# A change to a kernel

A Trainium2 kernel in raw Bass. Each change is traced through the code before it is run; then its result is given, and at the end why.

## The inputs

The reference program's inputs, by name, type and shape:

~~~text
L0_attn_x: float32 [4, 1024, 256]
L0_attn_W_DQ: float32 [256, 64]
L0_attn_W_UQ: float32 [64, 256]
L0_attn_W_QR: float32 [64, 128]
L0_attn_W_DKV: float32 [256, 64]
L0_attn_W_UK: float32 [64, 256]
L0_attn_W_UV: float32 [64, 256]
L0_attn_W_KR: float32 [256, 8]
L0_attn_W_O: float32 [256, 256]
L0_ffn_Wg: float32 [256, 8]
L0_ffn_W1: float32 [8, 256, 512]
L0_ffn_b1: float32 [8, 512]
L0_ffn_W2: float32 [8, 512, 256]
L0_ffn_b2: float32 [8, 256]
~~~

## The kernel

This version passes the check below. Parts that the changes do not touch are left out, as marked.

~~~python
from contextlib import ExitStack
import concourse.bass as bass
import numpy as np
from concourse import mybir
ALU = mybir.AluOpType
ACT = mybir.ActivationFunctionType
AX = mybir.AxisListType
F32 = mybir.dt.float32
I32 = mybir.dt.int32
U32 = mybir.dt.uint32
P = 128
B, S, D = 4, 1024, 256
HEADS, DH, DR, LAT = 16, 16, 8, 64
QUAD = 32
GROUPS = HEADS // 4
TILES = S // P
CHUNK = 512
CHUNKS = S // CHUNK
DT = D // P
QUARTER = S // 4
WEIGHT_LOADS = 8 + 2
E, TOPK, HID = 8, 2, 512
FT = HID // P
# ... lines 24 to 28 left out
TOKENS = B * S
REGION = TOKENS + P
SPARE = E * REGION
# ... lines 32 to 56 stand in the diff
         for kt in range(4 * c + 4) for hp in range(2)]
NU = len(UNITS)
PER_G = NU // GROUPS
C0 = 8
LAG = 6
S_SLOTS, P_SLOTS = 3, LAG + 2
def offset_in_chunk(c, kt):
    return max(0, kt - 4 * c) * P
def is_diag(u):
    _, c, kt, _ = UNITS[u]
# ... lines 67 to 106 left out
SCORES_AT, PROJ_RING_AT, HOLDER = score_ring()
# ... lines 108 to 110 left out
JOBS = {"proj": 8, "ot": 8, "at": 4, "wo": 4, "x1t": 4, "lg": 4, "rk": 1, "x_t": 4, "c_t": 2,
# ... lines 112 to 134 left out
    first, at = {}, 0
    for kind, n in sequence:
        first[kind, n] = at
# ... lines 138 to 150 left out
        self.n, self.reg, self.start, self.per, self.at = 0, None, 0, 0, 0
# ... lines 152 to 157 left out
        self.reg, self.start, self.per, self.at = reg, start, per, self.n
# ... lines 159 to 161 left out
def layer(nc, x, w_dq, w_uq, w_qr, w_dkv, w_uk, w_uv, w_kr, w_o, wg, w1, b1, w2, b2,
          c_ident, c_sel, c_rope, c_rope_q, c_tri, c_iota, out):
    ctx = ExitStack()
    with ctx:
        def sem(name):
            return ctx.enter_context(nc.semaphore(name))
        psum_scope = ExitStack()
        def psum(name, shape, where=None):
# ... lines 170 to 173 left out
        def sb(name, shape, dt=F32, where=None):
            return (where or keep).enter_context(nc.sbuf_tensor(name, shape, dt))
        ident = sb("ident", [P, P])
# ... lines 177 to 179 left out
        table = sb("table", [P, 2, MOE_TILES], I32)
        tile_expert = sb("tile_expert", [P, MOE_TILES])
        tail_row = sb("tail_row", [P, E], I32)
# ... lines 183 to 189 stand in the diff
        row_gate = sb("row_gate", [P, MOE_TILES])
        dest = sb("dest", [P, Y_SLOTS, 1], U32)
        dummy = sb("padding_rows", [P, Y_SLOTS, 1])
# ... lines 193 to 196 left out
        shift = sb("shift", [P, PIECES, PIECE, 1])
# ... lines 198 to 203 left out
        s_z0 = [sem(f"first_rows_loaded{m}") for m in range(4)]
        s_z = sem("z_loaded")
        s_scat = sem("x1_scattered")
        s_zero = sem("weights_zeroed")
        s_pool0 = sem("constants_set")
        s_setup = sem("weights_padded")
        s_qk = sem("scores_ready")
# ... lines 211 to 213 left out
        s_pv = sem("pv_done")
        s_acc = sem("acc_evacuated")
        ready = {k: sem(f"{k}_in_psum") for k in JOBS}
        taken = {k: sem(f"{k}_taken") for k in JOBS}
# ... lines 218 to 225 left out
        s_w = sem("expert_weights_loaded")
        tails_ready, tables_ready = sem("tail_rows_ready"), sem("tile_tables_ready")
# ... lines 228 to 235 stand in the diff
        s_y_ps, s_y = sem("expert_out_in_psum"), sem("expert_out_ready")
        s_gate = sem("expert_out_weighed")
        s_yst = [sem(f"expert_out_stored{i}") for i in range(Y_SLOTS)]
        s_dest = sem("destinations_ready")
        c_dest = sem("destination_chain")
        s_in = [sem(f"piece_loaded{i}") for i in range(PIECES)]
        s_sum = sem("piece_summed")
# ... lines 243 to 245 left out
        s_shift = sem("final_shift_ready")
        s_o = sem("out_ready")
        s_ost = sem("out_stored")
        c_fp = sem("final_pool_chain")
# ... lines 250 to 299 stand in the diff
        NT, NTHR = MOE_TILES, TOKENS // P
        EXPERT, READ = range(2)
# ... lines 302 to 308 left out
        stats = sb("stats", [P, TILES, 6], where=A)
        mv = sb("mv", [P, TILES, 2], where=A)
        rstd = sb("rstd", [P, TILES, 1], where=A)
# ... lines 312 to 315 left out
        topf = sb("topf", [P, TILES, E], where=A)
# ... lines 317 to 337 left out
        def banks_for_proj(b, n, sequence):
            if sequence is None:
                slot = PROJ_RING_AT[b, n] % S_SLOTS
# ... lines 341 to 343 left out
        x_tiles = x.rearrange("b (n t p) d -> (b n) p t d", t=2, p=P)
        x_batch = x.rearrange("b (t p) d -> b p t d", p=P)
# ... lines 346 to 348 left out
        w1_experts = w1.rearrange("e (t p) n -> e p t n", p=P)
        ps_x, ps_h, ps_y = ([scores[:, k, i, :] for i in range(2)] for k in range(3))
        with nc.Block() as block:
# ... lines 352 to 358 stand in the diff
                    sp.dma_start(x_in[:, m % 2], x_tiles[b * 4 + m]).then_inc(s_xin[m % 2], 16)
                def body(b, nxt):
                    if b >= 2:
# ... lines 362 to 368 stand in the diff
                    if nxt:
# ... lines 370 to 372 left out
                sp.dma_start(wup[0:LAT, :, :, 0:DH].rearrange("p g j d -> p (g j) d"),
                             w_uq.rearrange("k (h d) -> k h d", d=DH)).then_inc(s_up, 16)
# ... lines 375 to 387 left out
                    sp.dma_start(w2_sb[:, e], w2[e].rearrange("(t p) n -> p t n", p=P)).then_inc(s_w, 16)
# ... lines 389 to 409 stand in the diff
                        sp.wait_ge(s_xsT_ps, n - R_SLOTS + 1)
# ... lines 411 to 425 stand in the diff
                        sp.nop(nofuse=True)
                    sp.dma_start(total[:, i], pieces_in[0][i]).then_inc(s_in[i], 16)
                    sp.dma_start(others[i % RING], pieces_in[1][i]).then_inc(s_in[i], 16)
                def piece_out(i):
                    sp.wait_ge(s_o, PIECE * (i + 1))
                    sp.nop(nofuse=True)
                    sp.dma_start(out_pieces[i], total[:, i]).then_inc(s_ost, 16)
                def all_stored(tiles):
# ... lines 434 to 456 stand in the diff
                all_stored(MOE_TILES)
                for i in range(OLD_PIECES, PIECES):
# ... lines 459 to 461 left out
                sp.wait_ge(s_ost, PIECES * 16)
                sp.wait_ge(s_w, 16 * WEIGHT_LOADS)
            @block.tensor
            def _(pe):
# ... lines 466 to 478 left out
                def job(kind, n, b, sequence=None):
# ... lines 480 to 483 left out
                    elif kind == "proj":
                        first = banks_before(sequence)[kind, n]
# ... lines 486 to 495 left out
                    else:
                        key = -1 if sequence is None else banks_before(sequence)[kind, n] % (2 * S_SLOTS)
                        if key in last:
# ... lines 499 to 505 stand in the diff
                            pe.wait_ge(s_xin[n % 2], (b * 2 + n // 2 - 1) * 16)
                        for dt in range(DT):
# ... lines 508 to 550 left out
                    elif kind == "wo":
                        pe.wait_ge(taken["at"], b * 4 + n + 1)
                        for t in range(2):
                            for dt in range(DT):
                                mm = nc.tensor.matmul(misc[:, t * D:(t + 1) * D],
                                                      attn_t[:, n % 2, dt, t * P:(t + 1) * P], wo[:, dt, :],
                                                      start=dt == 0, stop=dt == DT - 1)
                    elif kind == "x1t":
                        pe.wait_ge(s_x1, b * 8 + 2 * n + 2)
# ... lines 560 to 566 stand in the diff
                        pe.wait_ge(taken["x1t"], b * 4 + n + 2)
                        for m in range(2):
                            for dt in range(DT):
                                to = QUAD * (2 * m + dt)
# ... lines 571 to 592 left out
                def qk(b, u):
                    g, c, kt, _ = UNITS[u]
                    o = offset_in_chunk(c, kt)
                    if u % PER_G in (0, C0):
                        pe.wait_ge(taken["proj"], (b * GROUPS + g) * 4 + 2 * c + 2)
                    slots_free(SCORES_AT[b, u], 2)
# ... lines 599 to 606 stand in the diff
                    g, c, kt, hp = UNITS[u]
                    o = offset_in_chunk(c, kt)
                    if g == 0:
                        pe.wait_ge(taken["v"], b * 4 + kt // 2 + 1)
# ... lines 611 to 614 left out
                    else:
# ... lines 616 to 622 stand in the diff
                def body(b, late, nxt):
                    for u in range(0, NU, 2):
# ... lines 625 to 661 left out
                def rows_t(n, first=False):
                    slot, held = n % 2, n % R_SLOTS
# ... lines 664 to 666 left out
                    for dt in range(DT):
                        mm = nc.tensor.transpose(ps_x[slot][:, dt * P:(dt + 1) * P],
                                                 xs[held][:, dt * P:(dt + 1) * P], ident[:])
                    mm.then_inc(s_xsT_ps, 1)
# ... lines 671 to 684 stand in the diff
                    slot = n % 2
                    e = pe.value_load(table[0:1, EXPERT, bass.ds(n, 1)], min_val=0, max_val=E - 1)
# ... lines 687 to 715 left out
            def _(act):
# ... lines 717 to 724 left out
                def evac(kind, n, b, sequence=None):
# ... lines 726 to 728 left out
                    if kind == "x_t":
                        if not (isinstance(b, int) and b == 0):
                            act.wait_ge(ready["kr"], b * 3)
                        to = x_t[:, :, n * 2 * P:(n + 1) * 2 * P]
                    elif kind == "c_t":
                        if not (isinstance(b, int) and b == 0):
                            act.wait_ge(ready["proj"], b * 8)
                            act.wait_ge(ready["v"], b * 4)
                        nc.scalar.copy(latent[:, n * CHUNK:(n + 1) * CHUNK], misc).then_inc(taken[kind], 1)
                        return
# ... lines 739 to 747 stand in the diff
                            act.wait_ge(ready["wo"], b * 4 + n - 1)
                        else:
                            act.wait_ge(ready["ot"], b * 8 + 7)
                        to = attn_t[:, n % 2, :, :]
                    elif kind == "x1t":
                        if n >= 2:
                            act.wait_ge(ready["lg"], b * 4 + 1)
                        to = attn_t[:, n % 2, :, :]
                    nc.scalar.copy(to, m2).then_inc(taken[kind], 1)
                def acc_out(b, n):
                    units = PER_G * (n // 2) + (C0 if n % 2 == 0 else PER_G)
                    act.wait_ge(s_pv, (b * NU + units) // 2)
                    if b * 8 + n >= 2:
                        act.wait_ge(ready["ot"], b * 8 + n - 1)
                    nc.scalar.copy(o_t[:, n % 2, :], acc[:]).then_inc(s_acc, 1)
                def router_exp(b, h=None):
# ... lines 764 to 780 stand in the diff
                            acc_out(b, 2 * (u // PER_G))
                        if u % PER_G == LAG - 1:
                            if u >= PER_G:
# ... lines 784 to 789 left out
                        if b == 0 and u - 1 in FIRST_V:
# ... lines 791 to 798 stand in the diff
                                evac(kind, n, b - 1)
                            if kind in NEXT and nxt:
                                evac(kind, n, b + 1)
                act.dma_start(ident[:], c_ident).then_inc(s_first, 16)
                act.dma_start(wdown[:, :, 0:LAT], w_dq.rearrange("(t p) n -> p t n", p=P)).then_inc(s_first, 16)
                act.dma_start(wdown[:, :, LAT:P], w_dkv.rearrange("(t p) n -> p t n", p=P)).then_inc(s_first, 16)
# ... lines 805 to 814 left out
                def rows_out(n, slot, first=False):
                    act.wait_ge(s_xsT_ps, n + 1)
                    if not first:
                        act.wait_ge(s_h_ps, n - 1)
                    nc.scalar.copy(xs_t[:, slot].rearrange("p t n -> p (t n)"), ps_x[slot][:, 0:D]).then_inc(s_xsT, 1)
                def relu_out(n, slot, first=False):
                    act.wait_ge(s_h_ps, n + 1)
                    if not first:
# ... lines 823 to 841 stand in the diff
                for kind, n in TAIL:
# ... lines 843 to 858 left out
            def _(dve):
                main, late_t = Tally(), Tally()
                def evac(kind, n, b, sequence=None):
# ... lines 862 to 865 left out
                    if kind == "kr" and n == 0:
                        nc.vector.tensor_tensor(kr_part[:], misc[:, 0:QUARTER], rope_q[:], ALU.mult
                                                ).then_inc(taken[kind], 1)
                    elif kind == "kr":
                        nc.vector.tensor_copy(kr[:, (n - 1) * CHUNK:n * CHUNK], misc).then_inc(taken[kind], 1)
                    elif kind == "proj":
                        g, c = n // 2, n % 2
                        q_bank, k_bank = banks_for_proj(b, n, sequence)
# ... lines 874 to 883 stand in the diff
                        m4 = misc.rearrange("p (i j r) -> p i j r", i=4, j=4)
                        if not (isinstance(b, int) and b == 0):
                            dve.wait_ge(ready["at"], (b - 1) * 4 + 2 * c + 2)
                        nc.vector.reciprocal(recip[:], m4[:, :, :, DH]).then_inc(c_main, 1)
# ... lines 888 to 891 left out
                        ).then_inc(taken[kind], 1)
                    elif kind == "wo":
                        if b == 0:
# ... lines 895 to 905 stand in the diff
                        for t in range(2 * n, 2 * n + 2):
                            nc.vector.bn_aggr(mv[:, t, :], stats[:, t, :]).then_inc(s_stat, 1)
                    elif kind == "lg" and n % 2 == 0:
                        nc.vector.tensor_copy(lg_t[:], misc[:, 0:2 * P]).then_inc(taken[kind], 1)
                    elif kind == "lg":
                        by = misc[:, 0:2 * P].rearrange("p (t m a q) -> p t m a q", t=2, m=2, a=DT)
                        to = lg[:, 2 * n - 2:2 * n + 2, :].rearrange("p (m t) e -> p t m e", m=2)
# ... lines 913 to 920 left out
                def step(ins):
                    ins.then_inc(c_late, 1)
                    dve.wait_ge(c_late, late_t.next())
# ... lines 924 to 964 left out
                def positions(b, h=None):
                    ts, tiles = span(h), tiles_of(h)
# ... lines 967 to 972 left out
                def send_off(b, h=None):
                    ts = span(h)
                    step(nc.vector.tensor_scalar(token[:, ts], token[:, ts], float(S), None, ALU.add))
# ... lines 976 to 985 stand in the diff
                        step(nc.vector.tensor_copy(load[:, 0, :], load[:, TILES, :]))
# ... lines 987 to 993 stand in the diff
                    o = offset_in_chunk(c, kt)
# ... lines 995 to 1011 stand in the diff
                            ahead, n = PROJ_JOBS[u - 1]
                            if b + ahead < B:
                                evac("proj", n, b + ahead)
# ... lines 1015 to 1036 left out
                        if late and u == POS_AT + 3:
                            send_off(b - 1)
# ... lines 1039 to 1046 stand in the diff
                plan_steps = Tally()
                def plan_step(ins):
# ... lines 1049 to 1164 left out
                def expert_out(n):
                    dve.wait_ge(s_y_ps, n + 1)
                    e = dve.value_load(table[0:1, EXPERT, bass.ds(n, 1)], min_val=0, max_val=E - 1)
                    nc.vector.tensor_tensor(y_raw[:, n % 2, :], ps_y[n % 2][:, 0:D], b2_sb[:, e, :], ALU.add).then_inc(s_y, 1)
                    dve.wait_ge(c_dest, 3 * n + 3)
                    dve.nop(nofuse=True)
                    dve.wait_ge(s_y, n + 1)
# ... lines 1172 to 1181 stand in the diff
                        nc.vector.bn_stats(fst[:, i, t, :], total[:, i, t, :]).then_inc(s_bn, 1)
                    dve.wait_ge(s_bn, (i + 1) * PIECE)
                    dve.nop(nofuse=True)
                    for t in range(PIECE):
                        nc.vector.bn_aggr(fmv[:, i, t, :], fst[:, i, t, :]).then_inc(s_st, 1)
                def shift_of(k, lo, hi):
                    dve.wait_ge(s_rs, k + 1)
                    dve.nop(nofuse=True)
                    nc.vector.scalar_tensor_tensor(shift[:, lo:hi], fmv[:, lo:hi, :, 0:1], -1.0, frs[:, lo:hi],
                                                   ALU.mult, ALU.mult).then_inc(s_shift, 1)
# ... lines 1192 to 1203 stand in the diff
                dve.wait_ge(s_w, 16 * WEIGHT_LOADS)
                for slot in range(Y_SLOTS):
                    nc.vector.tensor_scalar(dummy[:, slot], lane, float(slot * P), None, ALU.add).then_inc(c_main, 1)
                    v = main.next()
                dve.wait_ge(c_main, v)
                for kind, n in TAIL:
# ... lines 1210 to 1224 left out
                        plan_stage(n, True)
                    elif kind == "tile":
# ... lines 1227 to 1237 stand in the diff
                def mask(b, u):
                    _, c, kt, _ = UNITS[u]
                    o = offset_in_chunk(c, kt)
                    pool.wait_ge(s_clip, b * NU + u + 1)
# ... lines 1242 to 1245 left out
                def rstd_of(b, h=None):
                    ts = span(h)
# ... lines 1248 to 1252 left out
                def scatter(b, n, h=None):
                    k, t = n % 2, n // 2
                    if t == tiles_of(h)[0] and k == 0:
                        pool.wait_ge(s_posr, part(b, h))
                        pool.wait_ge(s_x1, part(b, h, TILES))
# ... lines 1258 to 1264 stand in the diff
                            rstd_of(b - 1)
                        if late and u in SCATTER_AT:
                            scatter(b - 1, SCATTER_AT.index(u))
                        if is_diag(u):
                            mask(b, u)
# ... lines 1270 to 1279 stand in the diff
                    slot = n % Y_SLOTS
# ... lines 1281 to 1294 left out
                def turn(n):
                    send_rows(n - 1)
# ... lines 1297 to 1306 stand in the diff
                nc.gpsimd.memset(fexpo[:], -0.5).then_inc(c_fp, 1)
                chained.next()
                for kind, n in TAIL:
                    if kind == "norm":
                        rstd_of(B - 1, n)
                    elif kind == "tile" and n >= 1:
# ... lines 1313 to 1319 stand in the diff
def constants():
    ident = np.eye(P, dtype=np.float32)
    sel = np.zeros((P, 4, P), np.float32)
    for d in range(DR):
        for j in range(4):
            for half in range(2):
                for q in range(4):
                    to = QUAD * j + DH + DR * half + d
# ... lines 1328 to 1331 left out
    rope = np.ones((P, S), np.float32)
# ... lines 1333 to 1336 left out
    rope_q = np.concatenate([rope[0:QUAD, j * QUARTER:(j + 1) * QUARTER] for j in range(4)])
# ... lines 1338 to 1345 left out
def kernel(**inputs):
# ... lines 1347 to 1351 left out
    for name, a in given.items():
        arrays[f"in_{name}_dram"] = a
        args.append(nc.dram_tensor(f"in_{name}_dram", a.shape, mybir.dt.from_np(a.dtype), kind="ExternalInput").ap())
# ... lines 1355 to 1358 left out
~~~

## The check

Each version is built for the chip and then run in the instruction-level simulator with its race detector on. The run must end, and the outputs must be finite and agree with the reference within bounds. A version can fail by a data race, a semaphore race, a deadlock, NaN or inf, wrong values, a read of memory that it has not written, or a refusal by the build. The simulator fills memory that was never written with NaN and refuses most reads of bytes that still belong to an earlier tile. The race detector takes semaphore waits and drains, with what follows from them, as order. Queue order serves between TensorE's matmuls and transposes, except in the row-tile case below; on another engine it does not order a compute instruction's write after an earlier compute instruction's read, whatever the distance. It also counts as data races, when nothing orders them, two engines on one PSUM bank and 32-partition quadrant, reads included; two matmuls from different row tiles of one tiling mode into one bank and quadrant; and two Pool instructions in which different Q7 cores both read or both write the same 16 partitions, the cores being counted from each operand's start partition. A wait on an engine's compute instruction covers its earlier compute instructions. Most reads of SBUF or PSUM bytes last written under another tensor's name are refused, padding included.

## Change 1, to the kernel above

~~~diff
--- before.py
+++ after.py
@@ -32,25 +32,21 @@
 MOE_TILES = (TOKENS * TOPK + E * (P - 1)) // P
 SECOND = ((B - 1) * S * TOPK - E * (P - 1) + P - 1) // P
 THIRD = SECOND + ((B - 1) * S * TOPK - SECOND * P + E * (P - 1)) // P
-R_SLOTS, Y_SLOTS, W1_SLOTS = 6, 4, 3
+R_SLOTS, Y_SLOTS, W1_SLOTS, W1_AHEAD = 6, 4, 12, 8
 TAIL_TILES = 24
 TAILS_AT = 20
 PIECE, PIECES = 2, TOKENS // (2 * P)
-OLD_PIECES, RING, GROUP = 3 * (TOKENS // (2 * P)) // 4, 8, 3
-LOADS_AT = {THIRD + 7: range(0, 4), THIRD + 8: range(4, 8), THIRD + 11: range(8, OLD_PIECES)}
-def for_pieces(first):
-    at = {}
-    for i in range(OLD_PIECES):
-        at.setdefault(THIRD + first + 2 * (i // GROUP) + (i % GROUP > 0), []).append(i)
-    return at
-SUMS_AT, STATS_AT = for_pieces(3), for_pieces(4)
-RSTDS_AT = {THIRD + 6 + 2 * k: k for k in range(OLD_PIECES // GROUP)}
-SHIFTS_AT = {THIRD + 8 + 2 * k: k for k in range(OLD_PIECES // GROUP)}
-OUT_AT = {THIRD + 9 + i: i for i in range(MOE_TILES - THIRD - 9)}
-LAST_BEHIND = OLD_PIECES - 2
-W1_COPIES_AT = (3 * 24 + 16, 3 * 24 + 18)
+OLD_PIECES, RING, GROUP = 3 * (TOKENS // (2 * P)) // 4, 8, 2
+EARLY = 8
+LOADS_AT = [THIRD + 7 + 3 * i // 4 for i in range(OLD_PIECES)]
+STATS_AT = {THIRD + 5 + i + i // 3: i for i in range(EARLY)}
+RSTDS_AT = {THIRD + 7 + i + i // 3: i // GROUP for i in range(1, EARLY, GROUP)}
+SHIFTS_AT = {THIRD + 9 + i + i // 3: i // GROUP for i in range(1, EARLY, GROUP)}
+OUT_AT = {THIRD + 10: 0, THIRD + 11: 1, THIRD + 13: 2, THIRD + 14: 3, THIRD + 15: 4}
+LAST_BEHIND = EARLY
+def shifts(i):
+    return i // GROUP if i < EARLY else EARLY // GROUP + i - EARLY
 ROW = D + 4
-HOME = TILES * HEADS * 17
 DUMMY = 4 * P
 ROWS_OUT = DUMMY + TOKENS
 UNITS = [(g, c, kt, hp) for g in range(GROUPS) for c in range(CHUNKS)
@@ -183,7 +179,7 @@
         w2_sb = sb("w2_sb", [P, E, FT, D])
         b1_rows = sb("b1_rows", [E * FT, P])
         b2_sb = sb("b2_sb", [P, E, D])
-        w1_sb = sb("w1_sb", [P, W1_SLOTS, DT, HID])
+        w1_sb = sb("w1_sb", [P, 4, DT * HID])
         b1_t = sb("b1_t", [P, E * FT])
         mine = sb("mine", [P, 2, 1])
         destf = sb("destf", [P, MOE_TILES])
@@ -228,8 +224,7 @@
         tails_zero = sem("region_tails_zeroed")
         c_tab = sem("table_chain")
         s_xs = [sem(f"rows_loaded{i}") for i in range(R_SLOTS)]
-        s_w1 = sem("up_weights_loaded")
-        s_copied = [sem(f"up_weights_copied{i}") for i in range(DT)]
+        s_w1 = [sem(f"up_weights_loaded{i}") for i in range(W1_SLOTS)]
         s_bias_ps, s_bias = sem("bias_t_in_psum"), sem("bias_t_ready")
         s_xsT_ps, s_xsT = sem("rows_t_in_psum"), sem("rows_t_ready")
         s_h_ps, s_hT = sem("hidden_t_in_psum"), sem("hidden_t_ready")
@@ -250,50 +245,47 @@
         c_main, c_late, c_pool = sem("dve_chain"), sem("dve_chain_late"), sem("pool_chain")
         attn_scope = ExitStack()
         A = attn_scope
-        homes = sb("homes", [P, 4 * HOME + P], where=A)
-        def home(region, at, *shape):
-            view = homes[:, region * HOME + at:region * HOME + at + int(np.prod(shape))]
-            if len(shape) == 1:
-                return view
-            if len(shape) == 2:
-                return view.rearrange("p (a b) -> p a b", a=shape[0])
-            return view.rearrange("p (a b c) -> p a b c", a=shape[0], b=shape[1])
-        w1_all = homes[:, 0:4 * HOME].rearrange("p (e k) -> p e k", e=E)[:, :, 0:DT * HID]
-        v_aug = [home(0, 0, TILES, HEADS, DH + 1), sb("values_odd", [P, TILES, HEADS, DH + 1], where=A)]
-        x_t = home(1, 0, DT, S)
-        heads = [home(2, 0, 2, S), sb("heads_odd", [P, 2, S], where=A)]
-        rope = home(3, 0, S)
-        rope_q = home(3, S, QUARTER)
-        sel = home(3, S + QUARTER, 4, P)
-        wuv = home(3, S + QUARTER + 4 * P, D)
-        wdown = home(3, S + QUARTER + 4 * P + D, DT, P)
+        heads = sb("heads", [P, 2, 2, S], where=A)
+        x_t = sb("x_t", [P, DT, S], where=A)
+        wdown = sb("wdown", [P, DT, P], where=A)
         wup = sb("wup", [P, GROUPS, 4, QUAD], where=A)
         wkr = sb("wkr", [P, DT, QUAD], where=A)
+        wuv = sb("wuv", [P, D], where=A)
         wo = sb("wo", [P, DT, D], where=A)
         wgate = sb("wgate", [P, DT, QUAD], where=A)
         lg_t = sb("lg_t", [P, 2 * P], where=A)
+        sel = sb("sel", [P, 4, P], where=A)
         tri = sb("tri", [P, 2, P], where=A)
+        rope = sb("rope", [P, S], where=A)
+        rope_q = sb("rope_q", [P, QUARTER], where=A)
         x_in = sb("x_in", [P, 2, 2, D], where=A)
         latent = sb("latent", [P, S], where=A)
         kr_part = sb("kr_part", [P, QUARTER], where=A)
         kr = sb("kr", [P, S], where=A)
+        v_aug = sb("v_aug", [P, 2, TILES, HEADS, DH + 1], where=A)
         p_sb = sb("p_sb", [P, P_SLOTS, 2, CHUNK], where=A)
         o_t = sb("o_t", [P, 2, CHUNK], where=A)
         recip = sb("recip", [P, 4, 4], where=A)
         attn = sb("attn", [P, TILES, D], where=A)
         attn_t = sb("attn_t", [P, 2, DT, 2 * P], where=A)
-        z = [sb(f"z{i}", [P, TILES, ROW], where=A) for i in range(2)]
+        z = sb("z", [P, 2, TILES, ROW], where=A)
         token = sb("token", [P, TILES, 1], where=A)
         gate_all = sb("gate_all", [P, TOPK, TILES], where=A)
         total = p_sb[:].rearrange("p a b (t d) -> p (a b) t d", d=D)
-        others = [half[:].rearrange("p t d -> p (t d)")[:, i * PIECE * D:(i + 1) * PIECE * D]
-                  .rearrange("p (t d) -> p t d", d=D) for half in z for i in range(RING // 2)]
-        late = heads[1][:].rearrange("p k n -> p (k n)")
-        h_t = late[:, 0:2 * HID].rearrange("p (i f n) -> p i f n", i=2, f=FT)
-        xs_t = late[:, 2 * HID:2 * HID + 2 * D].rearrange("p (i t n) -> p i t n", i=2, t=DT)
-        y_raw = late[:, 2 * HID + 2 * D:].rearrange("p (i n) -> p i n", i=2)
+        others = [half[:, i * PIECE * D:(i + 1) * PIECE * D].rearrange("p (t d) -> p t d", d=D)
+                  for half in (z[:, 1].rearrange("p t d -> p (t d)"), attn[:].rearrange("p t d -> p (t d)"))
+                  for i in range(RING // 2)]
+        x_t_flat = x_t[:].rearrange("p t n -> p (t n)")
+        h_t = x_t_flat[:, 0:2 * HID].rearrange("p (i f n) -> p i f n", i=2, f=FT)
+        xs_t = x_t_flat[:, 2 * HID:2 * HID + 2 * D].rearrange("p (i t n) -> p i t n", i=2, t=DT)
+        y_raw = x_t_flat[:, 2 * HID + 2 * D:].rearrange("p (i n) -> p i n", i=2)
         y = x_in[:].rearrange("p i t n -> p (i t) n")
-        xs = [row[:, i * ROW:(i + 1) * ROW] for row in (kr, latent) for i in range(R_SLOTS // 2)]
+        xs = [home[:, i * ROW:(i + 1) * ROW] for home in (kr, latent) for i in range(R_SLOTS // 2)]
+        w1_homes = [w1_sb[:, i] for i in range(4)]
+        w1_homes += [home[:, 0].rearrange(order)[:, i * DT * HID:(i + 1) * DT * HID]
+                     for home, order in ((v_aug, "p t h d -> p (t h d)"), (z, "p t d -> p (t d)")) for i in range(2)]
+        w1_homes += [heads[:, i, k] for i in range(2) for k in range(2)]
+        w1_t = [home.rearrange("p (t n) -> p t n", t=DT) for home in w1_homes]
         def piece(at, *shape):
             view = plan[:, at:at + int(np.prod(shape))]
             return view if len(shape) == 1 else view.rearrange("p (a b) -> p a b", a=shape[0])
@@ -352,7 +344,7 @@
             @block.sync
             def _(sp):
                 for m in range(4):
-                    sp.dma_start(z[0][:, 2 * m:2 * m + 2, 0:D], x_tiles[m]).then_inc(s_z0[m], 16)
+                    sp.dma_start(z[:, 0, 2 * m:2 * m + 2, 0:D], x_tiles[m]).then_inc(s_z0[m], 16)
                 def x_in_load(b, m):
                     sp.wait_ge(ready["x_t"], b * 4 + m - 1)
                     sp.nop(nofuse=True)
@@ -362,7 +354,7 @@
                         sp.wait_ge(s_scat, 256 * (b - 1))
                     sp.nop(nofuse=True)
                     if b >= 1:
-                        sp.dma_start(z[b % 2][:, :, 0:D], x_batch[b]).then_inc(s_z, 16)
+                        sp.dma_start(z[:, b % 2, :, 0:D], x_batch[b]).then_inc(s_z, 16)
                     if nxt:
                         x_in_load(b + 1, 0)
                         x_in_load(b + 1, 1)
@@ -389,21 +381,6 @@
                 sp.dma_start(b2_sb[:], b2.partition_broadcast(P)).then_inc(s_w, 16)
                 for b in range(1, B):
                     body(b, b < B - 1)
-                def load_up(e):
-                    sp.nop(nofuse=True)
-                    sp.dma_start(w1_all[:, e].rearrange("p (t n) -> p t n", t=DT), w1_experts[e]).then_inc(s_w1, 16)
-                sp.wait_ge(ready["c_t"], 2 * B)
-                sp.wait_ge(ready["kr"], 3 * (B - 1) + 1)
-                load_up(2)
-                load_up(3)
-                sp.wait_ge(s_pv, (B - 1) * (NU // 2))
-                load_up(0)
-                load_up(1)
-                sp.wait_ge(taken["proj"], 16 * B)
-                sp.wait_ge(taken["kr"], 3 * B)
-                sp.wait_ge(ready["v"], 4 * B)
-                load_up(6)
-                load_up(7)
                 def load_rows(n, slot, first=False):
                     row = sp.value_load(table[0:1, READ, bass.ds(n, 1)], min_val=0, max_val=SPARE)
                     if not first:
@@ -411,15 +388,30 @@
                         sp.wait_ge(s_gate, n - R_SLOTS + 1)
                     sp.nop(nofuse=True)
                     sp.dma_start(xs[slot], xs_d[bass.ds(row, P), :]).then_inc(s_xs[slot], 16)
+                def load_up(n, slot, first=False):
+                    e = sp.value_load(table[0:1, EXPERT, bass.ds(n, 1)], min_val=0, max_val=E - 1)
+                    if not first:
+                        sp.wait_ge(s_h_ps, n - W1_SLOTS + 1)
+                    sp.nop(nofuse=True)
+                    sp.dma_start(w1_t[slot], w1_experts[bass.ds(e, 1)].rearrange("o p t n -> p (o t) n")
+                                 ).then_inc(s_w1[slot], 16)
                 sp.wait_ge(s_zero_rows, 1)
                 sp.dma_start(xs_d[SPARE:SPARE + P, :], zero_rows).then_inc(s_spare, 16)
-                sp.wait_ge(s_qk, (B - 1) * NU + 3 * PER_G)
-                load_up(4)
-                load_up(5)
                 sp.wait_ge(tables_ready, 1)
                 sp.wait_ge(s_scat, 256 * (B - 1))
-                for n in range(R_SLOTS):
+                load_rows(0, 0, True)
+                load_up(0, 0, True)
+                load_rows(1, 1, True)
+                for n in range(1, 4):
+                    load_up(n, n, True)
+                for n in range(2, R_SLOTS):
                     load_rows(n, n, True)
+                sp.wait_ge(s_pv, (B - 1) * (NU // 2))
+                for n in range(4, 8):
+                    load_up(n, n, True)
+                sp.wait_ge(s_qk, B * NU)
+                for n in range(8, W1_SLOTS):
+                    load_up(n, n, True)
                 def piece_in(i):
                     if i >= RING:
                         sp.wait_ge(s_sum, i - RING + 1)
@@ -434,23 +426,27 @@
                     for slot in range(Y_SLOTS):
                         sp.wait_ge(s_yst[slot], 16 * len(range(slot, tiles, Y_SLOTS)))
                     sp.nop(nofuse=True)
-                for n in range(R_SLOTS, MOE_TILES):
+                for n in range(4, MOE_TILES):
+                    if n + W1_AHEAD == SECOND:
+                        sp.wait_ge(tables_ready, 2)
                     if n == SECOND:
-                        sp.wait_ge(tables_ready, 2)
                         sp.wait_ge(tails_zero, 16 * E)
                         sp.wait_ge(s_spare, 16)
                         sp.wait_ge(s_scat, 256 * B)
-                    load_rows(n, n % R_SLOTS)
+                    if n >= R_SLOTS:
+                        load_rows(n, n % R_SLOTS)
+                    if W1_SLOTS <= n + W1_AHEAD < MOE_TILES:
+                        load_up(n + W1_AHEAD, (n + W1_AHEAD) % W1_SLOTS)
                     if TAILS_AT <= n < TAILS_AT + E:
                         if n == TAILS_AT:
                             sp.wait_ge(tails_ready, 1)
                         e = n - TAILS_AT
                         row = sp.value_load(tail_row[0:1, e:e + 1], min_val=0, max_val=SPARE - P)
                         sp.dma_start(xs_d[bass.ds(row, P), :], zero_rows).then_inc(tails_zero, 16)
-                    if n in LOADS_AT:
-                        if n == THIRD + 7:
-                            all_stored(THIRD)
-                        for i in LOADS_AT[n]:
+                    if n == LOADS_AT[0]:
+                        all_stored(THIRD)
+                    for i in range(OLD_PIECES):
+                        if n == LOADS_AT[i]:
                             piece_in(i)
                 for i in range(LAST_BEHIND):
                     piece_out(i)
@@ -499,7 +495,7 @@
                             pe.wait_ge(*last[key])
                         last[key] = taken[kind], b * JOBS[kind] + n + 1
                     if kind == "x_t":
-                        rows = z[0][:, 2 * n:2 * n + 2] if b == 0 else x_in[:, n % 2]
+                        rows = z[:, 0, 2 * n:2 * n + 2] if b == 0 else x_in[:, n % 2]
                         if b == 0:
                             pe.wait_ge(s_z0[n], 16)
                         else:
@@ -560,7 +556,7 @@
                         for dt in range(DT):
                             for t in range(2):
                                 mm = nc.tensor.transpose(misc[:, (dt * 2 + t) * P:(dt * 2 + t + 1) * P],
-                                                         z[b % 2][:, 2 * n + t, dt * P:(dt + 1) * P], ident[:])
+                                                         z[:, b % 2, 2 * n + t, dt * P:(dt + 1) * P], ident[:])
                     elif kind == "lg" and n % 2 == 0:
                         if b == 0:
                             pe.wait_ge(s_setup, 6)
@@ -599,8 +595,8 @@
                     for j in range(4):
                         rows = slice(QUAD * j, QUAD * (j + 1))
                         mm = nc.tensor.matmul(scores[:, SCORES_AT[b, u + j // 2] % S_SLOTS, j % 2, o:CHUNK],
-                                              heads[g % 2][rows, 1, kt * P:(kt + 1) * P],
-                                              heads[g % 2][rows, 0, c * CHUNK + o:(c + 1) * CHUNK],
+                                              heads[rows, g % 2, 1, kt * P:(kt + 1) * P],
+                                              heads[rows, g % 2, 0, c * CHUNK + o:(c + 1) * CHUNK],
                                               start=True, stop=True)
                     mm.then_inc(s_qk, 2)
                 def pv(b, u):
@@ -616,7 +612,7 @@
                         pe.wait_ge(s_clip, b * NU + u + 2)
                     for j in range(4):
                         mm = nc.tensor.matmul(acc[QUAD * j:QUAD * j + DH + 1, o:CHUNK],
-                                              v_aug[b % 2][:, kt, 4 * g + j, :],
+                                              v_aug[:, b % 2, kt, 4 * g + j, :],
                                               p_sb[:, (u + j // 2) % P_SLOTS, j % 2, o:CHUNK],
                                               start=kt == 0, stop=kt == 4 * c + 3)
                     mm.then_inc(s_pv, 1)
@@ -671,14 +667,13 @@
                 def up(n, first=False):
                     slot, held = n % 2, n % W1_SLOTS
                     pe.wait_ge(s_xsT, n + 1)
-                    for half in range(DT):
-                        pe.wait_ge(s_copied[half], n + 1)
+                    pe.wait_ge(s_w1[held], 16 * (n // W1_SLOTS + 1))
                     if not first:
                         pe.wait_ge(s_hT, n - 1)
                     for f in range(FT):
                         for dt in range(DT):
                             mm = nc.tensor.matmul(ps_h[slot][:, f * P:(f + 1) * P],
-                                                  w1_sb[:, held, dt, f * P:(f + 1) * P], xs_t[:, slot, dt, :],
+                                                  w1_t[held][:, dt, f * P:(f + 1) * P], xs_t[:, slot, dt, :],
                                                   start=dt == 0, stop=dt == DT - 1)
                     mm.then_inc(s_h_ps, 1)
                 def down(n, first=False):
@@ -739,9 +734,9 @@
                     elif kind == "v":
                         if b >= 2:
                             act.wait_ge(s_pv, (b - 1) * (NU // 2))
-                        elif n == 0:
-                            act.wait_ge(s_pool0, 1 + 3 * b)
-                        to = v_aug[b % 2][:, 2 * n:2 * n + 2, :, 0:DH]
+                        elif b == 0 and n == 0:
+                            act.wait_ge(s_pool0, 1)
+                        to = v_aug[:, b % 2, 2 * n:2 * n + 2, :, 0:DH]
                         m2 = m2.rearrange("p t (h d) -> p t h d", d=DH)
                     elif kind == "at":
                         if n >= 2:
@@ -764,17 +759,6 @@
                     act.wait_ge(s_dexp, part(b, h))
                     nc.scalar.activation(ex[:, span(h)].rearrange("p t e -> p (t e)"),
                                          dlt[:, span(h)].rearrange("p t e -> p (t e)"), ACT.Exp).then_inc(s_eexp, 1)
-                def up_copy(n):
-                    if n == 0:
-                        act.wait_ge(s_w1, 16 * E)
-                        act.wait_ge(tables_ready, 1)
-                    if n == SECOND:
-                        act.wait_ge(tables_ready, 2)
-                    if n >= W1_SLOTS:
-                        act.wait_ge(s_h_ps, n - W1_SLOTS + 1)
-                    e = act.value_load(table[0:1, EXPERT, bass.ds(n, 1)], min_val=0, max_val=E - 1)
-                    nc.scalar.mul(w1_sb[:, n % W1_SLOTS, 1].unsqueeze(1), w1_all[:, bass.ds(e, 1), HID:2 * HID], 2.0
-                                  ).then_inc(s_copied[1], 1)
                 def body(b, late, nxt):
                     for u in range(NU):
                         if u % PER_G == C0 - 1 + LAG:
@@ -791,8 +775,6 @@
                             evac("v", FIRST_V[u - 1], 0)
                         if b == B - 1 and u - 1 in LAST_JOBS:
                             evac(*LAST_JOBS[u - 1], b)
-                        if b == B - 1 and u in W1_COPIES_AT:
-                            up_copy(W1_COPIES_AT.index(u))
                         if u - 1 in MISC_JOBS and MISC_JOBS[u - 1][0] in ACT_TAKES:
                             kind, n = MISC_JOBS[u - 1]
                             if kind in LATE and late:
@@ -823,19 +805,17 @@
                         act.wait_ge(s_y_ps, n - 1)
                     e = act.value_load(table[0:1, EXPERT, bass.ds(n, 1)], min_val=0, max_val=E - 1)
                     for f in range(FT):
-                        out = nc.scalar.activation(h_t[:, slot, f, :], ps_h[slot][:, f * P:(f + 1) * P], ACT.Relu,
+                        out = nc.scalar.activation(h_t[:, slot, f, :], ps_h[slot][:, f * P:(f + 1) * P], ACT.Relu, scale=2.0,
                                                    bias=b1_t[:, bass.ds(e * FT + f, 1)])
                     out.then_inc(s_hT, 1)
                 def piece_done(i):
-                    act.wait_ge(s_shift, i // GROUP + 1 if i < OLD_PIECES else OLD_PIECES // GROUP + i - OLD_PIECES + 1)
+                    act.wait_ge(s_shift, shifts(i) + 1)
                     for t in range(PIECE):
                         nc.scalar.activation(total[:, i, t, :], total[:, i, t, :], ACT.Identity,
                                              bias=shift[:, i, t, :], scale=frs[:, i, t, :]).then_inc(s_o, 1)
                 def turn(n):
                     if n + 1 < MOE_TILES:
                         rows_out(n + 1, (n + 1) % 2, n < 1)
-                    if n + 2 < MOE_TILES:
-                        up_copy(n + 2)
                     relu_out(n, n % 2, n < 2)
                     if n in OUT_AT:
                         piece_done(OUT_AT[n])
@@ -874,10 +854,10 @@
                         cs = slice(c * CHUNK, (c + 1) * CHUNK)
                         if not (isinstance(b, int) and b * GROUPS + g < 2):
                             dve.wait_ge(s_qk, (b * GROUPS + g - 1) * PER_G)
-                        nc.vector.tensor_tensor(heads[g % 2][:, 0, cs], q_bank, rope[:, cs], ALU.mult
+                        nc.vector.tensor_tensor(heads[:, g % 2, 0, cs], q_bank, rope[:, cs], ALU.mult
                                                 ).then_inc(taken[kind], 1)
                         dve.wait_ge(taken["kr"], b * 3 + c + 2)
-                        nc.vector.tensor_tensor(heads[g % 2][:, 1, cs], k_bank, kr[:, cs], ALU.add
+                        nc.vector.tensor_tensor(heads[:, g % 2, 1, cs], k_bank, kr[:, cs], ALU.add
                                                 ).then_inc(taken[kind], 1)
                     elif kind == "ot":
                         g, c = n // 2, n % 2
@@ -895,11 +875,11 @@
                             dve.wait_ge(s_z0[n], 16)
                         else:
                             dve.wait_ge(s_z, b * 16)
-                        zz = z[b % 2][:, 2 * n:2 * n + 2, 0:D]
+                        zz = z[:, b % 2, 2 * n:2 * n + 2, 0:D]
                         nc.vector.tensor_tensor(zz, m2, zz, ALU.add).then_inc(taken[kind], 1)
                         dve.wait_ge(taken[kind], b * 4 + n + 1)
                         for t in range(2 * n, 2 * n + 2):
-                            nc.vector.bn_stats(stats[:, t, :], z[b % 2][:, t, 0:D]).then_inc(c_late, 1)
+                            nc.vector.bn_stats(stats[:, t, :], z[:, b % 2, t, 0:D]).then_inc(c_late, 1)
                             v = late_t.next()
                         dve.wait_ge(c_late, v)
                         dve.nop(nofuse=True)
@@ -976,10 +956,10 @@
                     if not (isinstance(b, int) and b == 0):
                         dve.wait_ge(s_scat, b * 256)
                     dve.nop(nofuse=True)
-                    step(nc.vector.tensor_copy(z[b % 2][:, ts, D:D + 1], token[:, ts]))
-                    step(nc.vector.tensor_copy(z[b % 2][:, ts, D + 1:D + 2], topf[:, ts, 0:1]))
-                    step(nc.vector.tensor_copy(z[b % 2][:, ts, D + 2:D + 3], gate_all[:, 1, ts].unsqueeze(2)))
-                    step(nc.vector.tensor_tensor(z[b % 2][:, ts, D + 3:D + 4], gate_all[:, 0, ts].unsqueeze(2),
+                    step(nc.vector.tensor_copy(z[:, b % 2, ts, D:D + 1], token[:, ts]))
+                    step(nc.vector.tensor_copy(z[:, b % 2, ts, D + 1:D + 2], topf[:, ts, 0:1]))
+                    step(nc.vector.tensor_copy(z[:, b % 2, ts, D + 2:D + 3], gate_all[:, 1, ts].unsqueeze(2)))
+                    step(nc.vector.tensor_tensor(z[:, b % 2, ts, D + 3:D + 4], gate_all[:, 0, ts].unsqueeze(2),
                                                  gate_all[:, 1, ts].unsqueeze(2), ALU.subtract))
                     nc.vector.tensor_copy(pos[:, :, ts], posf[:, :, ts]).then_inc(s_posr, 1)
                     if h != 0:
@@ -987,7 +967,7 @@
                 def norm(b, t, h=None):
                     if t == tiles_of(h)[0]:
                         dve.wait_ge(s_rstd, part(b, h))
-                    nc.vector.tensor_scalar(z[b % 2][:, t, 0:D], z[b % 2][:, t, 0:D], mv[:, t, 0:1], rstd[:, t, :],
+                    nc.vector.tensor_scalar(z[:, b % 2, t, 0:D], z[:, b % 2, t, 0:D], mv[:, t, 0:1], rstd[:, t, :],
                                             ALU.subtract, ALU.mult).then_inc(s_x1, 1)
                 def clip(b, u):
                     _, c, kt, _ = UNITS[u]
@@ -995,17 +975,6 @@
                     dve.wait_ge(s_exp, b * NU + u + 1)
                     pp = p_sb[:, u % P_SLOTS, :, o:CHUNK]
                     nc.vector.tensor_scalar(pp, pp, EXP_LO, EXP_HI, ALU.max, ALU.min).then_inc(s_clip, 1)
-                def up_copy(n):
-                    if n == 0:
-                        dve.wait_ge(s_w1, 16 * E)
-                        dve.wait_ge(tables_ready, 1)
-                    if n == SECOND:
-                        dve.wait_ge(tables_ready, 2)
-                    if n >= W1_SLOTS:
-                        dve.wait_ge(s_h_ps, n - W1_SLOTS + 1)
-                    e = dve.value_load(table[0:1, EXPERT, bass.ds(n, 1)], min_val=0, max_val=E - 1)
-                    nc.vector.tensor_scalar(w1_sb[:, n % W1_SLOTS, 0].unsqueeze(1), w1_all[:, bass.ds(e, 1), 0:HID],
-                                            2.0, None, ALU.mult).then_inc(s_copied[0], 1)
                 def body(b, late, nxt):
                     for u in range(NU):
                         if u - 1 in PROJ_JOBS:
@@ -1039,8 +1008,6 @@
                         if b == B - 1 and u == BIAS_AT + 1:
                             dve.wait_ge(s_bias_ps, 1)
                             nc.vector.tensor_copy(b1_t[:], misc_bank[:, 0:E * FT]).then_inc(s_bias, 1)
-                        if b == B - 1 and u in W1_COPIES_AT:
-                            up_copy(W1_COPIES_AT.index(u))
                         if b == B - 1 and PLAN_AT <= u < PLAN_AT + PLAN_STAGES * PLAN_EVERY and (u - PLAN_AT) % PLAN_EVERY == 0:
                             plan_stage((u - PLAN_AT) // PLAN_EVERY, False)
                         clip(b, u)
@@ -1172,10 +1139,9 @@
                     nc.vector.scalar_tensor_tensor(y[:, n % Y_SLOTS, :], y_raw[:, n % 2, :], row_gate[:, n:n + 1],
                                                    xs[n % R_SLOTS][:, 0:D], ALU.mult, ALU.add).then_inc(s_gate, 1)
                 def stats_of(i):
-                    if i >= OLD_PIECES:
-                        dve.wait_ge(s_in[i], 32)
-                        dve.nop(nofuse=True)
-                        nc.vector.tensor_tensor(total[:, i], total[:, i], others[i % RING], ALU.add).then_inc(s_sum, 1)
+                    dve.wait_ge(s_in[i], 32)
+                    dve.nop(nofuse=True)
+                    nc.vector.tensor_tensor(total[:, i], total[:, i], others[i % RING], ALU.add).then_inc(s_sum, 1)
                     dve.wait_ge(s_sum, i + 1)
                     dve.nop(nofuse=True)
                     for t in range(PIECE):
@@ -1192,12 +1158,10 @@
                 def turn(n):
                     if n < MOE_TILES:
                         destinations(n)
-                    if n + 2 < MOE_TILES:
-                        up_copy(n + 2)
                     if n >= 1:
                         expert_out(n - 1)
-                    for i in STATS_AT.get(n, []):
-                        stats_of(i)
+                    if n in STATS_AT:
+                        stats_of(STATS_AT[n])
                     if n in SHIFTS_AT:
                         k = SHIFTS_AT[n]
                         shift_of(k, k * GROUP, (k + 1) * GROUP)
@@ -1227,11 +1191,11 @@
                         turn(n)
                 for n in range(TAIL_TILES, MOE_TILES + 1):
                     turn(n)
-                for i in range(OLD_PIECES, PIECES):
+                for i in range(EARLY, PIECES):
                     stats_of(i)
-                    if i > OLD_PIECES:
-                        shift_of(OLD_PIECES // GROUP + i - 1 - OLD_PIECES, i - 1, i)
-                shift_of(OLD_PIECES // GROUP + PIECES - 1 - OLD_PIECES, PIECES - 1, PIECES)
+                    if i > EARLY:
+                        shift_of(shifts(i - 1), i - 1, i)
+                shift_of(shifts(PIECES - 1), PIECES - 1, PIECES)
             @block.gpsimd
             def _(pool):
                 chain = Tally()
@@ -1258,7 +1222,7 @@
                         pool.nop(nofuse=True)
                     nc.gpsimd.indirect_dma_start(
                         out=xs_d, out_offset=bass.IndirectOffsetOnAxis(ap=pos[:, k, t:t + 1], axis=0),
-                        in_=z[b % 2][:, t, :], in_offset=None).then_inc(s_scat, 16)
+                        in_=z[:, b % 2, t, :], in_offset=None).then_inc(s_scat, 16)
                 def body(b, late):
                     for u in range(NU):
                         if late and u == RSTD_AT:
@@ -1270,10 +1234,9 @@
                 nc.gpsimd.memset(wup[:], 0.0).then_inc(s_zero, 1)
                 nc.gpsimd.memset(wkr[:], 0.0).then_inc(s_zero, 1)
                 nc.gpsimd.memset(wgate[:], 0.0).then_inc(s_zero, 1)
-                nc.gpsimd.memset(v_aug[0], 1.0).then_inc(s_pool0, 1)
+                nc.gpsimd.memset(v_aug[:], 1.0).then_inc(s_pool0, 1)
                 nc.gpsimd.memset(expo[:], -0.5).then_inc(s_pool0, 1)
                 nc.gpsimd.memset(load[:], 0.0).then_inc(s_pool0, 1)
-                nc.gpsimd.memset(v_aug[1][:], 1.0).then_inc(s_pool0, 1)
                 for b in range(B):
                     body(b, b > 0)
                 def send_rows(n):
@@ -1297,10 +1260,6 @@
                     m = n - SCATTERS_FROM
                     if 0 <= m < 2 * TILES:
                         scatter(B - 1, m, m // TILES)
-                    for i in SUMS_AT.get(n, []):
-                        pool.wait_ge(s_in[i], 32)
-                        pool.nop(nofuse=True)
-                        nc.gpsimd.tensor_tensor(total[:, i], total[:, i], others[i % RING], ALU.add).then_inc(s_sum, 1)
                     if n in RSTDS_AT:
                         k = RSTDS_AT[n]
                         rstds_of(k * GROUP, (k + 1) * GROUP)
@@ -1313,7 +1272,7 @@
                         turn(n)
                 for n in range(TAIL_TILES, MOE_TILES + 1):
                     turn(n)
-                for i in range(OLD_PIECES, PIECES):
+                for i in range(EARLY, PIECES):
                     rstds_of(i, i + 1)
         psum_scope.close()
         attn_scope.close()
~~~

### Trace

1. The diff, in order:
- Constants: W1_SLOTS 3 to 12, W1_AHEAD = 8, GROUP 3 to 2, EARLY = 8; new LOADS_AT, STATS_AT, RSTDS_AT, SHIFTS_AT, OUT_AT, `shifts(i)`.
- `w1_sb` becomes four homes. `s_w1` becomes twelve semaphores; `s_copied` goes.
- `homes` is dissolved. `heads`, `v_aug` and `z` become single tensors. `h_t`, `xs_t`, `y_raw` move into `x_t`; `others` moves to `z[:, 1]` and `attn`; `w1_homes` covers `w1_sb`, `v_aug[:, 0]`, `z[:, 0]` and `heads`.
- SP: `load_up(e)` and its waits become a per-tile `load_up(n, slot)`.
- PE: `up` waits on `s_w1[held]` and reads `w1_t[held]`.
- ACT: `up_copy` goes; Relu gets `scale=2.0`; `piece_done` waits on `shifts(i) + 1`.
- DVE: `up_copy` goes, `stats_of` always adds, and the turn tables and closing loop change.
- Pool: one memset of `v_aug`, no sums, closing loop from EARLY.

2. Numbers. MOE_TILES = (8192 + 1016)//128 = 71. SECOND = (6144 - 1016 + 127)//128 = 5255//128 = 41. THIRD = 41 + (6144 - 5248 + 1016)//128 = 41 + 14 = 55. PIECES = 16 and OLD_PIECES = 12. PER_G = 24, NU = 96.

3. Do the weight homes fit, and are they free? A slot needs 1024 elements. `v_aug[:, 0]` has 8*16*17 = 2176 and `z[:, 0]` has 8*260 = 2080, so each holds two. Each `heads[:, i, k]` is exactly 1024. Slots 4 and 5 follow `sp.wait_ge(s_pv, (B - 1) * (NU // 2))`, 144, which ends batch 2, the last user of even `v_aug`. Slots 6 and 7 also follow `s_scat` 768 and `tables_ready` 1. The plan consumes routing of batch 2, hence its x1t reads, though the stage lines are left out. Slots 8 to 11 follow `s_qk` 384, every score matmul. No conflict shows.

4. Do rows land in `kr` and `latent` too early, now that the `taken["proj"]`, `taken["kr"]` and `ready["v"]` waits are gone? SP still waits `tables_ready` 1. Where it is incremented relative to the last proj jobs is left out; the old DVE `up_copy(0)` at u = 88 waited on it. The printed lines neither settle nor break this order, so no finding rests on it.

5. Weight recycling. First loads fill slots 0 to 11. At n = 4, `load_up(12, 0)` waits `s_h_ps` 1, which is up(0) finished. At n = 62, `load_up(70, 10)` waits 59, up(58). PE for tile 12 waits `s_w1[0]` at 32, for tile 70 `s_w1[10]` at 96. Each semaphore has one load in flight, so full counts are meaningful. At n = 33, 33 + 8 = 41, so SP takes `tables_ready` 2 before reading column 41. Closed.

6. ACT and DVE lost their own `tables_ready` waits. `relu_out` reads `table` after `s_h_ps`, which follows PE's `s_w1`, which follows an SP load issued after the table wait. `expert_out` follows through `s_y_ps`. The order survives transitively.

7. Factor two. Relu of 2.0 times the PSUM value plus bias equals doubled weights plus bias. The Trainium skill's ScalarE page gives func(scale * in + bias), so doubling happens before the bias. Closed.

8. `v_aug` ones: the single memset covers both halves under `s_pool0` 1. ACT waits for 1 at b = 0, n = 0, and batch 1 follows on ACT. The printed count drops from 4 to 3, and the only printed wait for 4, `1 + 3 * b`, is gone.

9. Tail addresses and loads. `x_t` has 2048 elements: h_t 1024, xs_t 512, y_raw 512. `others` has four 512-element pieces in each of two halves. LOADS_AT is 62, 62, 63, 64, 65, 65, 66, 67, 68, 68, 69, 70. Piece 8 waits `s_sum` 1 and piece 11 waits 4. STATS_AT has turns 60, 61, 62, 64, 65, 66, 68, 69, so pieces 0 to 7 are summed within the turns. Piece 0 at turn 60 needs SP's n = 62, whose row load waits `s_gate` 57 and is met by turn 57. No cycle.

10. RSTDS_AT for i = 1, 3, 5, 7: 55 + 7 + i + i//3 gives 63, 66, 68, 71, with k = 0 to 3. Pool runs `range(TAIL_TILES, MOE_TILES + 1)`, whose last turn is 71. All four run, the last by exactly one turn.

11. SHIFTS_AT for the same i: 55 + 9 + i + i//3 gives 65, 68, 70, 73. Does DVE reach 73? Its loop is `for n in range(TAIL_TILES, MOE_TILES + 1): turn(n)`, so its last turn is 71. The closing loop starts at EARLY = 8, and its first call is `shift_of(shifts(8), 8, 9)` with k = 4. Nothing calls `shift_of(3, 6, 8)`: the hunks show the whole of `turn` and everything from the last turns to the end of the DVE block. `shift[:, 6:8]` therefore has no writer.

12. Effect on counts. `s_shift` gets 3 increments from the turns and 8 from the closing calls for pieces 8 to 15, in all 11. `piece_done(15)` waits `shifts(15) + 1` = 4 + 7 + 1 = 12. That wait can never be met, and SP hangs behind it.

13. Is something met before the hang? OUT_AT gives ACT pieces 0 to 4 at turns 65, 66, 68, 69, 70. Pieces 0 and 1 need 1, pieces 2 and 3 need 2, piece 4 needs 3; all are supplied. ACT's closing lines are left out, but the remaining pieces must be finished for SP's `piece_out`. Piece 5 needs 3. Piece 6 needs `shifts(6) + 1` = 4, and the fourth increment is that of `shift_of(4, 8, 9)`. Its wait `s_rs` 5 is met by Pool's four grouped calls plus `rstds_of(8, 9)`. So the wait passes and ACT reads `bias=shift[:, 6, t, :]`.

14. What does that read find? `shift` is a tensor of its own, without `where=A`, and its only printed writer is `shift_of`. Those bytes were never written and hold NaN. There is no race on them, as no writer exists. `frs[:, 6]` and `total[:, 6]` are written and ordered through DVE.

15. Ranking. The missing group 3 shift is certain on every schedule. With ACT taking pieces in ascending order, its first consequence is the unwritten `shift[:, 6]` used as a bias. NaN in the output is the same fault seen later, and the wait for 12 is a certain hang after that. The undecided order of step 4 is only possible. The forecast is failure by a read of never-written memory, with the hang or a NaN report as alternative labels.

Verdict before the run: it reads memory that it has not written, or goes out of bounds (chance of passing: 3 in 100).

### Result

The version read memory that it had not written, or went out of bounds.

~~~text
RuntimeError: Attempt to read data for sbuf tensor shift (id: 26) accessed memory that's uninitialized
~~~

## Trying a fix

Step 11 found this fault: the message's tensor `shift` lacks group 3, because the new `SHIFTS_AT` names turn 73 while the last turn is 71. A repair can supply `shift_of(3, 6, 8)` before `shift_of(4, 8, 9)`; capping the key at `MOE_TILES` keeps that order.

~~~diff
--- before.py
+++ after.py
@@ -42,5 +42,5 @@
 STATS_AT = {THIRD + 5 + i + i // 3: i for i in range(EARLY)}
 RSTDS_AT = {THIRD + 7 + i + i // 3: i // GROUP for i in range(1, EARLY, GROUP)}
-SHIFTS_AT = {THIRD + 9 + i + i // 3: i // GROUP for i in range(1, EARLY, GROUP)}
+SHIFTS_AT = {min(THIRD + 9 + i + i // 3, MOE_TILES): i // GROUP for i in range(1, EARLY, GROUP)}
 OUT_AT = {THIRD + 10: 0, THIRD + 11: 1, THIRD + 13: 2, THIRD + 14: 3, THIRD + 15: 4}
 LAST_BEHIND = EARLY
~~~

The keys become 65, 68, 70 and 71, all distinct, so `s_shift` reaches 4 + 8 = 12. At turn 71 DVE waits for `s_rs` 4 from Pool's turn 71; `expert_out(70)` has already raised `s_gate` by then, so no cycle shows. The risk left is a race or count in left-out lines that the first fault hid, above all the order of step 4. A pass is more likely than not. Chance of passing: 77 in 100.

The patched version passed the check.

The pass confirms that moving group 3 to turn 71 is enough, and it cures the fault. The patched version was not run on a chip. At turn 71 DVE now waits for `s_rs` 4 before it reaches `stats_of(8)`. By the printed lines, a call right after `stats_of(8)` in the closing loop would also do; that was not run. The forecast's link from `s_gate` to Pool's turn 71 guessed at left-out lines.

## Why change 1 failed

A turn table schedules only the keys that its loop reaches, and the code after the loop must supply every group that no reached key supplies. This rule is the code's arithmetic. The old kernel's shift turns were 63, 65, 67 and 69, all inside the loop.

A chip would be harmed (not run): pieces 6 and 7 would take a stray bias, then the last shift wait would outlast its increments and SP would hang.

The trace in hindsight. Step 11 decided the case. Step 13 rested on ACT's closing lines, which are left out, for the ascending order of pieces; the result agrees that an unwritten `shift` was read before the hang showed. Step 12's hang is absent from the patched version, which makes 4 + 8 = 12 increments for a last wait of 12.

Step 4's doubt, and the unseen plan lines behind step 3, concern lines that the repair leaves alone. The passing run raised no race there; that settles nothing about the chip.

To carry over. When a change reschedules work through a table keyed by loop turn, compute the largest key and compare it with the last turn, then check that the code after the loop supplies every group left over, in the order that the waits count. A counting semaphore may still pass on a later group's increment and hide the skipped one.
